# Routed-expert stage: how the Pool queue is held before its indirect gathers and accumulating scatters

A Trainium2 kernel in raw Bass, reviewed for correctness before it was run.

## The reference

~~~python
import numpy as np
import jax
import jax.numpy as jnp
def _softmax(x, axis=-1):
    return jax.nn.softmax(x, axis=axis)
def _gelu(x):
    return jax.nn.gelu(x, approximate=True)
def _silu(x):
    return jax.nn.silu(x)
def _sigmoid(x):
    return jax.nn.sigmoid(x)
def _layernorm(x, axis=-1, eps=1e-05):
    m = jnp.mean(x, axis=axis, keepdims=True)
    v = jnp.var(x, axis=axis, keepdims=True)
    return (x - m) / jnp.sqrt(v + eps)
def _scatter_add(tgt, idx, src, axis=0):
    return tgt.at[idx].add(src)
def _segment_sum(src, seg, n):
    return jax.ops.segment_sum(src, seg, n)
kernel_name = 'mk_prb_d2_jaxref_r4_3f01c6'
def setup_inputs(seed: int=0):
    np.random.seed(seed)
    _w = jnp.asarray
    def _L0_attn_setup():
        import jax, jax.numpy as jnp
        import numpy as np
        D_MODEL = 256
        D_QK = 256
        H = 16
        HEAD_DIM = D_QK // H
        V_DIM = D_MODEL // H
        B, S = (2, 512)
        key = jax.random.key(seed)
        ks = jax.random.split(key, 9)
        sd = 1.0 / np.sqrt(D_MODEL)
        return {'x': jax.random.normal(ks[0], (B, S, D_MODEL), dtype=jnp.float32), 'Wqk_w': jax.random.normal(ks[1], (2 * D_QK, D_MODEL), dtype=jnp.float32) * sd, 'Wqk_b': jax.random.normal(ks[2], (2 * D_QK,), dtype=jnp.float32) * 0.01, 'Wv_w': jax.random.normal(ks[3], (D_MODEL, D_MODEL), dtype=jnp.float32) * sd, 'Wv_b': jax.random.normal(ks[4], (D_MODEL,), dtype=jnp.float32) * 0.01, 'Wn_w': jax.random.normal(ks[5], (H, D_MODEL), dtype=jnp.float32) * sd, 'Wn_b': jax.random.normal(ks[6], (H,), dtype=jnp.float32) * 0.01, 'Wo_w': jax.random.normal(ks[7], (D_MODEL, D_MODEL), dtype=jnp.float32) * sd, 'Wo_b': jax.random.normal(ks[8], (D_MODEL,), dtype=jnp.float32) * 0.01}
    _L0_attn_in = _L0_attn_setup()
    def _L0_ffn_setup():
        import jax, jax.numpy as jnp
        import numpy as np
        E = 32
        K = 4
        H = 256
        I = 128
        B, S = (2, 512)
        T = B * S
        C = 256
        ROUTED_SCALE = 1.0
        def _silu_and_mul(gu):
            g, u = jnp.split(gu, 2, axis=-1)
            return jax.nn.silu(g) * u
        key = jax.random.key(seed)
        ks = jax.random.split(key, 6)
        s = 0.02
        return {'hidden_states': jax.random.normal(ks[0], (B, S, H), jnp.float32), 'gate_w': jax.random.normal(ks[1], (E, H), jnp.float32) * s, 'w_gate_up': jax.random.normal(ks[2], (E, H, 2 * I), jnp.float32) * s, 'w_down': jax.random.normal(ks[3], (E, I, H), jnp.float32) * s, 'shared_w_gate_up': jax.random.normal(ks[4], (H, 2 * I), jnp.float32) * s, 'shared_w_down': jax.random.normal(ks[5], (I, H), jnp.float32) * s}
    _L0_ffn_in = _L0_ffn_setup()
    def _L1_attn_setup():
        import jax, jax.numpy as jnp
        import numpy as np
        B, T, D = (4, 2048, 256)
        H = 16
        HD = D // H
        TOP_K = 64
        key = jax.random.key(seed)
        ks = jax.random.split(key, 6)
        x = jax.random.normal(ks[0], (B, T, D), dtype=jnp.float32)
        Wq = jax.random.normal(ks[1], (D, D), dtype=jnp.float32) * 0.02
        Wk = jax.random.normal(ks[2], (D, D), dtype=jnp.float32) * 0.02
        Wv = jax.random.normal(ks[3], (D, D), dtype=jnp.float32) * 0.02
        Wo = jax.random.normal(ks[4], (D, D), dtype=jnp.float32) * 0.02
        w_score = jax.random.normal(ks[5], (HD,), dtype=jnp.float32) * 0.02
        return {'x': x, 'Wq': Wq, 'Wk': Wk, 'Wv': Wv, 'Wo': Wo, 'w_score': w_score}
    _L1_attn_in = _L1_attn_setup()
    def _L1_ffn_setup():
        import jax, jax.numpy as jnp
        import numpy as np
        DIM = 256
        HIDDEN = 768
        SCALE = 1.0 / 127.0
        def _dequant(w_int, dtype):
            return w_int.astype(dtype) * jnp.asarray(SCALE, dtype)
        key = jax.random.key(seed)
        k_x, k_g, k_u, k_d = jax.random.split(key, 4)
        x = jax.random.normal(k_x, (4, 512, DIM), dtype=jnp.float32)
        w_gate = jax.random.randint(k_g, (HIDDEN, DIM), -127, 128, dtype=jnp.int32)
        w_up = jax.random.randint(k_u, (HIDDEN, DIM), -127, 128, dtype=jnp.int32)
        w_down = jax.random.randint(k_d, (DIM, HIDDEN), -127, 128, dtype=jnp.int32)
        return {'x': x, 'w_gate': w_gate, 'w_up': w_up, 'w_down': w_down}
    _L1_ffn_in = _L1_ffn_setup()
    _d = {'L0_attn_x': _L0_attn_in['x'], 'L0_attn_Wqk_w': _L0_attn_in['Wqk_w'], 'L0_attn_Wqk_b': _L0_attn_in['Wqk_b'], 'L0_attn_Wv_w': _L0_attn_in['Wv_w'], 'L0_attn_Wv_b': _L0_attn_in['Wv_b'], 'L0_attn_Wn_w': _L0_attn_in['Wn_w'], 'L0_attn_Wn_b': _L0_attn_in['Wn_b'], 'L0_attn_Wo_w': _L0_attn_in['Wo_w'], 'L0_attn_Wo_b': _L0_attn_in['Wo_b'], 'L0_ffn_gate_w': _L0_ffn_in['gate_w'], 'L0_ffn_w_gate_up': _L0_ffn_in['w_gate_up'], 'L0_ffn_w_down': _L0_ffn_in['w_down'], 'L0_ffn_shared_w_gate_up': _L0_ffn_in['shared_w_gate_up'], 'L0_ffn_shared_w_down': _L0_ffn_in['shared_w_down'], 'L1_attn_Wq': _L1_attn_in['Wq'], 'L1_attn_Wk': _L1_attn_in['Wk'], 'L1_attn_Wv': _L1_attn_in['Wv'], 'L1_attn_Wo': _L1_attn_in['Wo'], 'L1_attn_w_score': _L1_attn_in['w_score'], 'L1_ffn_w_gate': _L1_ffn_in['w_gate'], 'L1_ffn_w_up': _L1_ffn_in['w_up'], 'L1_ffn_w_down': _L1_ffn_in['w_down']}
    _x0 = _d['L0_attn_x']
    _d['L0_attn_x'] = jax.random.normal(jax.random.fold_in(jax.random.key(seed), 1), (8, 1024, 256), dtype=_x0.dtype)
    del _x0
    return _d
def reference(L0_attn_x, L0_attn_Wqk_w, L0_attn_Wqk_b, L0_attn_Wv_w, L0_attn_Wv_b, L0_attn_Wn_w, L0_attn_Wn_b, L0_attn_Wo_w, L0_attn_Wo_b, L0_ffn_gate_w, L0_ffn_w_gate_up, L0_ffn_w_down, L0_ffn_shared_w_gate_up, L0_ffn_shared_w_down, L1_attn_Wq, L1_attn_Wk, L1_attn_Wv, L1_attn_Wo, L1_attn_w_score, L1_ffn_w_gate, L1_ffn_w_up, L1_ffn_w_down):
    def _L0_attn_ref(x, Wqk_w, Wqk_b, Wv_w, Wv_b, Wn_w, Wn_b, Wo_w, Wo_b):
        import jax, jax.numpy as jnp
        import numpy as np
        D_MODEL = 256
        D_QK = 256
        H = 16
        HEAD_DIM = D_QK // H
        V_DIM = D_MODEL // H
        B, S = (2, 512)
        b, s, _ = x.shape
        qk = x @ Wqk_w.T + Wqk_b
        qk = qk.reshape(b, s, 2, H, HEAD_DIM)
        q, k = (qk[:, :, 0], qk[:, :, 1])
        v = (x @ Wv_w.T + Wv_b).reshape(b, s, H, V_DIM)
        n = jnp.exp(-(x @ Wn_w.T + Wn_b))
        kv = jnp.einsum('bshd,bsht->bshdt', k, v)
        kv = jnp.cumsum(kv, axis=1)
        out = jnp.einsum('bshd,bshdt->bsht', q, kv)
        out = n[..., None] * out
        out = out.reshape(b, s, D_MODEL)
        return out @ Wo_w.T + Wo_b
    def _L0_ffn_ref(hidden_states, gate_w, w_gate_up, w_down, shared_w_gate_up, shared_w_down):
        import jax, jax.numpy as jnp
        import numpy as np
        E = 32
        K = 4
        H = 256
        I = 128
        B, S = (2, 512)
        T = B * S
        C = 256
        ROUTED_SCALE = 1.0
        def _silu_and_mul(gu):
            g, u = jnp.split(gu, 2, axis=-1)
            return jax.nn.silu(g) * u
        b, s, h = hidden_states.shape
        x = hidden_states.reshape(-1, h)
        t = x.shape[0]
        logits = x @ gate_w.T
        probs = jax.nn.softmax(logits, axis=-1)
        topk_w, topk_idx = jax.lax.top_k(probs, K)
        topk_w = topk_w / jnp.sum(topk_w, axis=-1, keepdims=True)
        topk_w = topk_w * ROUTED_SCALE
        e_flat = topk_idx.reshape(-1)
        w_flat = topk_w.reshape(-1)
        t_flat = jnp.repeat(jnp.arange(t), K)
        order = jnp.argsort(e_flat)
        e_s, w_s, t_s = (e_flat[order], w_flat[order], t_flat[order])
        counts = jax.ops.segment_sum(jnp.ones_like(e_s), e_s, num_segments=E)
        starts = jnp.cumsum(counts) - counts
        pos = jnp.arange(t * K) - starts[e_s]
        slot = jnp.minimum(pos, C)
        buf = jnp.zeros((E, C + 1, h), x.dtype).at[e_s, slot].set(x[t_s])
        gu = jnp.einsum('ech,ehi->eci', buf[:, :C], w_gate_up)
        expert_out = jnp.einsum('eci,eih->ech', _silu_and_mul(gu), w_down)
        expert_out = jnp.pad(expert_out, ((0, 0), (0, 1), (0, 0)))
        gate = jnp.where(pos < C, w_s, 0.0)[:, None]
        routed = jnp.zeros_like(x).at[t_s].add(expert_out[e_s, slot] * gate)
        shared = _silu_and_mul(x @ shared_w_gate_up) @ shared_w_down
        return (routed + shared).reshape(b, s, h)
    def _L1_attn_ref(x, Wq, Wk, Wv, Wo, w_score):
        import jax, jax.numpy as jnp
        import numpy as np
        B, T, D = (4, 2048, 256)
        H = 16
        HD = D // H
        TOP_K = 64
        b, t, d = x.shape
        top_k = min(TOP_K, t)
        def proj(W):
            return jnp.einsum('btd,ed->bte', x, W).reshape(b, t, H, HD).transpose(0, 2, 1, 3)
        q = proj(Wq)
        k = proj(Wk)
        v = proj(Wv)
        idx_scores = jnp.einsum('bhtd,d->bht', k, w_score)
        _, top_idx = jax.lax.top_k(idx_scores, top_k)
        idx = top_idx[..., None]
        k_sparse = jnp.take_along_axis(k, idx, axis=2)
        v_sparse = jnp.take_along_axis(v, idx, axis=2)
        scale = HD ** (-0.5)
        scores = jnp.einsum('bhtd,bhkd->bhtk', q, k_sparse) * scale
        attn = jax.nn.softmax(scores, axis=-1)
        out = jnp.einsum('bhtk,bhkd->bhtd', attn, v_sparse)
        out = out.transpose(0, 2, 1, 3).reshape(b, t, d)
        return jnp.einsum('btd,ed->bte', out, Wo)
    def _L1_ffn_ref(x, w_gate, w_up, w_down):
        import jax, jax.numpy as jnp
        import numpy as np
        DIM = 256
        HIDDEN = 768
        SCALE = 1.0 / 127.0
        def _dequant(w_int, dtype):
            return w_int.astype(dtype) * jnp.asarray(SCALE, dtype)
        wg = _dequant(w_gate, x.dtype)
        wu = _dequant(w_up, x.dtype)
        wd = _dequant(w_down, x.dtype)
        gate = jnp.einsum('bsd,hd->bsh', x, wg)
        up = jnp.einsum('bsd,hd->bsh', x, wu)
        h = jax.nn.silu(gate) * up
        return jnp.einsum('bsh,dh->bsd', h, wd)
    x = L0_attn_x
    xn = _layernorm(x, axis=-1)
    x = x + _L0_attn_ref(xn, L0_attn_Wqk_w, L0_attn_Wqk_b, L0_attn_Wv_w, L0_attn_Wv_b, L0_attn_Wn_w, L0_attn_Wn_b, L0_attn_Wo_w, L0_attn_Wo_b) + _L0_ffn_ref(xn, L0_ffn_gate_w, L0_ffn_w_gate_up, L0_ffn_w_down, L0_ffn_shared_w_gate_up, L0_ffn_shared_w_down)
    xn = _layernorm(x, axis=-1)
    x = x + _L1_attn_ref(xn, L1_attn_Wq, L1_attn_Wk, L1_attn_Wv, L1_attn_Wo, L1_attn_w_score) + _L1_ffn_ref(xn, L1_ffn_w_gate, L1_ffn_w_up, L1_ffn_w_down)
    return x
_drawn_inputs = setup_inputs
def setup_inputs(seed=0):
    import zlib
    import numpy as np
    out = dict(_drawn_inputs(seed))
    spreads = {}
    factors = {'L0_attn_Wqk_b': 3.432,
     'L0_attn_Wv_b': 6.641,
     'L0_attn_Wn_b': 5.039,
     'L0_attn_Wo_b': 64.0,
     'L0_ffn_gate_w': 8.0,
     'L0_ffn_w_gate_up': 8.0,
     'L0_ffn_w_down': 8.0,
     'L0_ffn_shared_w_gate_up': 8.0,
     'L0_ffn_shared_w_down': 8.0,
     'L1_attn_Wq': 64.0,
     'L1_attn_Wk': 64.0,
     'L1_attn_Wv': 64.0,
     'L1_attn_Wo': 64.0,
     'L1_attn_w_score': 64.0}
    for name, (base, spread) in spreads.items():
        noise = np.random.default_rng([zlib.crc32(name.encode()), seed]).standard_normal(out[name].shape)
        drawn = base * np.exp(spread * noise) if base else spread * noise
        out[name] = jnp.asarray(drawn.astype(out[name].dtype))
    for name, factor in factors.items():
        out[name] = (out[name] * factor).astype(out[name].dtype)
    return out
~~~

## The kernel before

This version passed the check below.

Parts that the change does not touch are left out, as marked.

~~~python
from contextlib import ExitStack
import numpy as np
import concourse.bass as bass
from concourse import mybir
ALU = mybir.AluOpType
ACT = mybir.ActivationFunctionType
AX_X = mybir.AxisListType.X
F32 = mybir.dt.float32
BF16 = mybir.dt.bfloat16
I32 = mybir.dt.int32
P = 128
BATCH, SEQ, D = 8, 1024, 256
TOKENS = BATCH * SEQ
NT = TOKENS // P
BT = SEQ // P
KC = D // P
H, HD = 16, 16
NE, TOPE, CAP = 32, 4, 256
EPS = 1e-5
BIG = 3.0e38
PK, PV, PQ, PN, PL, PW = 0, 256, 512, 768, 784, 816
XW = D + NE
DUMP = TOKENS
ROWS = TOKENS + P
_C = {}
# ... lines 26 to 31 left out
CW = _w
# ... lines 33 to 62 left out
LN_MARKS = 15
def layernorm_stats(dve, step, x_all, ln, tile0, n):
# ... lines 65 to 73 left out
    step.wait()
    step.mark(dve.tensor_tensor(ve, ve, ln["mv"][:, 0:n, 1], ALU.add))
    step.wait()
    step.mark(dve.tensor_scalar(t.bitcast(I32), ve.bitcast(I32), 1, None, ALU.arith_shift_right))
    step.wait()
    step.mark(dve.tensor_scalar(r.bitcast(I32), t.bitcast(I32), -1, 0x5F3759DF, ALU.mult, ALU.add))
    step.wait()
    for k in range(3):
# ... lines 82 to 85 left out
        step.wait()
        last = dve.scalar_tensor_tensor(out=dst, in0=t, scalar=1.5, in1=r, op0=ALU.add, op1=ALU.mult)
        if k < 2:
            step.mark(last)
# ... lines 90 to 96 left out
def layer0_dense(nc, g, ins, dram):
    with ExitStack() as ctx:
        def sb(name, shape, dt=F32):
            return ctx.enter_context(nc.sbuf_tensor(name, shape, dt))
        def sem(name):
            return ctx.enter_context(nc.semaphore(name))
# ... lines 103 to 220 left out
        def _(pool):
# ... lines 222 to 226 left out
            def add_out_bias(n):
                pool.wait_ge(xn_done, n + 1)
                pool.tensor_tensor(x_all[:, n, :], x_all[:, n, :], bo[:, :], ALU.add).then_inc(xb_done, 1)
            pool.wait_ge(w_loaded, 16 * 7)
            pool.wait_ge(consts_ready, 1)
# ... lines 232 to 289 left out
        def _(dve):
            LN, KVQ, ROUTE = LN_MARKS, 0, 9
# ... lines 292 to 305 left out
            PER_TILE = 8
            def project(m, par):
                dve.wait_ge(kvp_done, m + 1)
                dve.tensor_tensor(k_sb[:, par, :], b_kv[:, 0:D], bproj[:, PK:PK + D], ALU.add)
                dve.tensor_tensor(vz[:, par, :, :].rearrange("p a (x e) -> p a x e", e=HD)[:, :, 0::3, :],
                                  b_kv[:, D:2 * D].rearrange("p (a x e) -> p a x e", x=2, e=HD),
                                  bproj[:, PV:PV + D].rearrange("p (a x e) -> p a x e", x=2, e=HD),
                                  ALU.add).then_inc(kv_done, 1)
                dve.wait_ge(qp_done, m + 1)
                dve.tensor_tensor(q_in[:, par, 0:304], b_q[:, 0:304], bproj[:, PQ:PW], ALU.add).then_inc(qin_done, 1)
            def route(m, par, cm, step):
                logits = q_in[:, par, 272:308]
# ... lines 318 to 325 left out
                dve.tensor_tensor(msum[:, (cm + 1) % 8, :], msum[:, cm, :], maskb[:, par, :],
                                  ALU.add).then_inc(mask_done, 1)
                dve.wait_ge(nexp_done, m + 1)
                dve.tensor_tensor(qs[:, par, :].rearrange("p (h e) -> p h e", h=H),
# ... lines 330 to 333 left out
                step.wait()
                step.mark(dve.tensor_reduce(ssum[:, :], ewm[:, :], AX_X, ALU.add))
                step.wait()
                step.mark(dve.reciprocal(rsum[:, :], ssum[:, :]))
                step.wait()
                dve.tensor_scalar(xn[:, par, D:XW], ewm[:, :], rsum[:, :], None, ALU.mult).then_inc(weights_done, 1)
            def shared_act(m, par, step):
                dve.wait_ge(tanh_done, m + 1)
                step.mark(dve.scalar_tensor_tensor(out=hg[:, :], in0=th[:, :], scalar=1.0, in1=b_tg[:, 256:384],
                                                   op0=ALU.add, op1=ALU.mult))
                step.wait()
                dve.scalar_tensor_tensor(out=hT[:, par, :], in0=hg[:, :], scalar=0.5, in1=b_tg[:, 384:512],
                                         op0=ALU.mult, op1=ALU.mult).then_inc(h_done, 1)
            def places(m):
                dve.wait_ge(pos_done, m + 1)
                dve.tensor_tensor(place[:, m, :], b_q[:, 304:336], far[:, :], ALU.add).then_inc(place_done, 1)
            def state(s, nxt):
                dve.wait_ge(s_done, s)
# ... lines 352 to 357 left out
            def residual(n):
                dve.wait_ge(xb_done, n + 1)
                dve.wait_ge(y_done, n + 1)
                dve.tensor_tensor(x_all[:, n, :], x_all[:, n, :], b_o[:, 256:512], ALU.add).then_inc(x1_done, 1)
            first = Chain(dve, dstep, fixed)
            project(0, 0)
# ... lines 364 to 430 left out
                    last = pe.transpose(b_t2[:, (2 + k) * P:(3 + k) * P], k_sb[:, par, k * P:(k + 1) * P], ident)
                last.then_inc(t2_done, 1)
            def v_pairs(par, hf):
                return vz[:, par, 4 * hf:4 * hf + 4, :].rearrange("p a (x e) -> p a x e", e=HD)[:, :, 0::3, :]
            def state(par, c):
                for k in range(KC):
                    last = pe.matmul(b_s[:, k * P:(k + 1) * P].rearrange("p (a x e) -> p a x e", x=2, e=HD),
                                     k_sb[:, par, k * P:(k + 1) * P], v_pairs(par, k),
                                     start=(c == 0 and k == 0), stop=(k == 1), skip_group_check=True)
                last.then_inc(s_done, 1)
            def head_scores(n, par):
                for j in range(4):
                    if j % 2 == 0:
                        pe.wait_ge(spread_done, 2 * n + j // 2 + 1)
                    pe.wait_ge(am_done, 4 * n + j + 1)
                    pe.matmul(b_a[j % 2][:, :], qkT[:, par, 2 + j // 2, :],
                              qbd[:, par, j // 2, 4 * (j % 2):4 * (j % 2) + 4, :], start=True,
                              stop=True).then_inc(a_done, 1)
            def attend(n, par, c):
                pe.wait_ge(am_done, 4 * n + 6)
                for hf in range(KC):
                    cols = slice(hf * P, (hf + 1) * P)
                    if c > 0:
                        pe.matmul(b_o[:, cols], sbd[:, par, hf, :], qkT[:, par, hf, :], start=True, stop=False,
                                  skip_group_check=True)
                    for eo in range(2):
                        for pr in range(4):
                            last = pe.matmul(b_o[32 * pr:32 * pr + 32, cols],
                                             vz[:, par, 4 * hf + pr, 32 * eo:32 * eo + 32],
                                             at[:, par, 8 * hf + 2 * pr + eo, :], start=(c == 0 and eo == 0),
                                             stop=(eo == 1), skip_group_check=True)
                last.then_inc(o_done, 1)
            def output(n, par):
                pe.wait_ge(oT_done, n + 1)
                for k in range(KC):
                    pe.matmul(b_o[:, 256:512], oT[:, par, k, :], wo[:, k, :], start=(k == 0), stop=False)
                pe.matmul(b_o[:, 256:512], hT[:, par, :], wsd[:, :], start=False, stop=True).then_inc(y_done, 1)
            pe.wait_ge(w_loaded, 16 * 7)
            pe.wait_ge(consts_ready, 1)
            transpose_norm(0, 0)
            project(0, 0, True)
            shared_up(0, 0)
            positions(0, 0, 0)
            def body(b, last):
                for c in range(BT):
                    n = b * BT + c
                    more = not (last and c == BT - 1)
                    par = (c + 1) % 2
                    pe.wait_ge(h_done, n + 1)
                    if more:
                        transpose_norm(n + 1, par)
                    transpose_qk(n, c % 2)
                    if c > 0:
                        pe.wait_ge(sbd_done, b * (BT - 1) + c)
                    if c < BT - 1:
                        state(c % 2, c)
                    if more:
                        project(n + 1, par, False)
                    head_scores(n, c % 2)
                    if more:
                        shared_up(n + 1, par)
                    attend(n, c % 2, c)
                    if more:
                        positions(n + 1, par, (c + 1) % 8)
                    output(n, c % 2)
            batches(pe, body)
def wait(eng, sem, value):
    if not isinstance(value, int) or value > 0:
        eng.wait_ge(sem, value)
def expert_slots(nc, g, dram):
    with ExitStack() as ctx:
        def sb(name, shape, dt=F32):
            return ctx.enter_context(nc.sbuf_tensor(name, shape, dt))
        def sem(name):
            return ctx.enter_context(nc.semaphore(name))
        cst, place, slot_rows = g["cst"], g["place"], g["slot_rows"]
        banks = g["banks"]
        place_i = sb("place_i", [P, NT, NE], I32)
        part_i = sb("part_i", [P, NT, NE], I32)
        lo = sb("lo", [P, NT, NE], BF16)
        hi = sb("hi", [P, NT, NE], BF16)
        iota_b = sb("iota_b", [P, 16], BF16)
        hot_hi = sb("hot_hi", [P, 2, NE, 16], BF16)
        hot_lo = sb("hot_lo", [P, 2, NE, 16], BF16)
        carry = sb("carry", [P, 2, 2, NE, 16], BF16)
        own = sb("own", [P, 4, 2, 8, 16])
        parts = sb("parts", [P, 4, 2, 16])
        table = sb("table", [P, 4, 16])
        slots_t = sb("slots_t", [2 * NE, P])
        empty = sb("empty", [P, 2 * NE])
        digits_done = sem("digits_done")
        hot_hi_done = sem("hot_hi_done")
        hot_lo_done = sem("hot_lo_done")
        carry_done = sem("carry_done")
        slots_done = sem("slots_done")
        own_done = sem("own_done")
        table_done = sem("table_done")
        table_moved = sem("table_moved")
        turned = sem("turned")
        rows_done = sem("rows_done")
        bstep = sem("bstep")
        block = ctx.enter_context(nc.Block())
        partc = cst[:, _C["part"][0]:_C["part"][1]]
        tile1 = _C["tile1"][0]
        ediag = cst[:, _C["ediag"][0]:_C["ediag"][1]]
        slots_v = dram["slots"].rearrange("(g q l) -> q g l", g=4, q=P)
        slots_back = dram["slots"].rearrange("(e s) -> e s", s=P)
        def tiles(eng, body):
            body(0, True)
            with eng.Fori(1, NT // 2) as i:
                body(i, False)
        @block.vector
        def _(dve):
            step = Chain(dve, bstep)
            step.mark(dve.tensor_scalar(place_i[:, :, :], place[:, :, :], float(CAP), None, ALU.min))
            dve.tensor_copy(iota_b[:, :], cst[:, _C["iota16"][0]:_C["iota16"][1]])
            step.wait()
            step.mark(dve.tensor_scalar(part_i[:, :, :], place_i[:, :, :], 4, None, ALU.arith_shift_right))
            step.wait()
            step.mark(dve.tensor_copy(hi[:, :, :], part_i[:, :, :]))
            step.mark(dve.tensor_scalar(place_i[:, :, :], place_i[:, :, :], 15, None, ALU.bitwise_and))
            step.wait()
            dve.tensor_copy(lo[:, :, :], place_i[:, :, :]).then_inc(digits_done, 1)
            dve.wait_ge(digits_done, 1)
            fixed = step.k
            def body(i, first):
                for par in range(2):
                    t = i * 2 + par
                    wait(dve, slots_done, t - 1)
                    dve.tensor_tensor(hot_lo[:, par, :, :], bcast(lo[:, t, :], 2, 16), bcast(iota_b[:, :], 1, NE),
                                      ALU.is_equal).then_inc(hot_lo_done, 1)
                    dve.tensor_tensor(hot_hi[:, par, :, :], bcast(hi[:, t, :], 2, 16), bcast(iota_b[:, :], 1, NE),
                                      ALU.is_equal).then_inc(hot_hi_done, 1)
                    dve.wait_ge(hot_lo_done, t + 1)
                    dve.tensor_scalar(carry[:, par, 0, :, :], hot_lo[:, par, :, :], partc, None, ALU.mult)
                    dve.tensor_scalar(carry[:, par, 1, :, :], hot_lo[:, par, :, :], cst[:, bass.ds(t + tile1, 1)],
                                      None, ALU.mult).then_inc(carry_done, 1)
            tiles(dve, body)
            step = Chain(dve, bstep, fixed)
            dve.wait_ge(slots_done, NT)
            for gr in range(4):
                last = dve.tensor_tensor(own[:, gr, :, :, :],
                                         banks[gr][:, 0:256].rearrange("p (x e l) -> p x e l", x=2, e=8),
                                         bcast(bcast(ediag, 2, 16), 1, 2), ALU.mult)
            step.mark(last)
            step.wait()
            for gr in range(4):
                last = dve.tensor_reduce(parts[:, gr, :, :], own[:, gr, :, :, :].rearrange("p x e l -> p x l e"), AX_X,
                                         ALU.add)
            step.mark(last)
            step.wait()
            step.mark(dve.scalar_tensor_tensor(out=table[:, :, :], in0=parts[:, :, 1, :], scalar=float(P),
                                               in1=parts[:, :, 0, :], op0=ALU.mult, op1=ALU.add))
            step.wait()
            dve.tensor_scalar(table[:, :, :], table[:, :, :], float(-P), None, ALU.add).then_inc(table_done, 1)
            dve.wait_ge(turned, 1)
            step.mark(dve.tensor_scalar(empty[:, :], banks[4][:, 0:2 * NE], 0.0,
                                        cst[:, _C["dump"][0]:_C["dump"][1]], ALU.is_lt, ALU.mult))
            step.wait()
            dve.tensor_tensor(slot_rows[:, :], banks[4][:, 0:2 * NE], empty[:, :], ALU.add).then_inc(rows_done, 1)
            dve.wait_ge(rows_done, 1)
        @block.tensor
        def _(pe):
            def body(i, first):
                for par in range(2):
                    t = i * 2 + par
                    pe.wait_ge(hot_hi_done, t + 1)
                    pe.wait_ge(carry_done, t + 1)
                    for gr in range(4):
                        last = pe.matmul(banks[gr][:, 0:256].rearrange("p (x e l) -> p x e l", x=2, e=8),
                                         hot_hi[:, par, 8 * gr:8 * gr + 8, :], carry[:, par, :, 8 * gr:8 * gr + 8, :],
                                         start=(first and par == 0), stop=False, skip_group_check=True)
                    last.then_inc(slots_done, 1)
            tiles(pe, body)
            pe.wait_ge(table_moved, 32)
            pe.transpose(banks[4][:, 0:2 * NE], slots_t[:, :],
                         cst[0:2 * NE, _C["ident"][0]:_C["ident"][0] + 2 * NE]).then_inc(turned, 1)
        @block.sync
        def _(sp):
            sp.wait_ge(table_done, 1)
            with nc.allow_non_contiguous_dma("slot table in 64-byte runs"):
                sp.dma_start(slots_v, table[:, :, :]).then_inc(table_moved, 16)
            sp.wait_ge(table_moved, 16)
            sp.dma_start(slots_t[:, :], slots_back).then_inc(table_moved, 16)
EU = 4
def routed_experts(nc, g, ins, dram):
    with ExitStack() as ctx:
        def sb(name, shape, dt=F32):
            return ctx.enter_context(nc.sbuf_tensor(name, shape, dt))
        def sem(name):
            return ctx.enter_context(nc.semaphore(name))
        cst, slot_rows = g["cst"], g["slot_rows"]
        wup = sb("wup", [P, EU, KC, D])
        wdn = sb("wdn", [P, EU, D])
        rows_now = sb("rows_now", [P, EU, 2], I32)
        xe = sb("xe", [P, EU, 2, XW])
        xeT = sb("xeT", [P, 2, KC, 2 * P])
        silu = sb("silu", [P, 2 * P])
        hT = sb("ehT", [P, 2, 2 * P])
        ye = sb("ye", [P, EU, 2, D])
        b_x, b_u, b_y = g["banks"][0:2], g["banks"][2:4], g["banks"][4:6]
        w_loaded = [sem(f"expert_w{k}") for k in range(EU)]
        x_loaded = [sem(f"expert_x{k}") for k in range(EU)]
        index_done = sem("index_done")
        turned = sem("xe_turned")
        xeT_done = sem("xeT_done")
        up_done = sem("up_done")
        silu_done = sem("silu_done")
        h_done = sem("eh_done")
        down_done = sem("down_done")
        ye_done = sem("ye_done")
        added = sem("added")
        block = ctx.enter_context(nc.Block())
        ident = cst[:, _C["ident"][0]:_C["ident"][1]]
        wup_v = ins["wup"].rearrange("e (k p) n -> e p k n", p=P)
        def experts(eng, body):
            body(0, True, False)
            with eng.Fori(1, NE // EU - 1) as i:
                body(i, False, False)
            body(NE // EU - 1, False, True)
        @block.sync
        def _(sp):
            def body(i, first, last):
                for k in range(EU):
                    e = i * EU + k
                    wait(sp, down_done, e - EU + 1)
                    sp.dma_start(wup[:, k, :, :], wup_v[e]).then_inc(w_loaded[k], 16)
                    sp.dma_start(wdn[:, k, :], ins["wdn"][e]).then_inc(w_loaded[k], 16)
            experts(sp, body)
        @block.gpsimd
        def _(pool):
            def gather(e, k):
                wait(pool, ye_done, e - EU + 1)
                pool.tensor_copy(rows_now[:, k, :], slot_rows[:, bass.ds(e * 2, 2)]).then_inc(index_done, 1)
                pool.wait_ge(index_done, e + 1)
                pool.wait_ge(index_done, 1)
                for hf in range(2):
                    pool.indirect_dma_start(out=xe[:, k, hf, :], out_offset=None, in_=dram["xrows"],
                                            in_offset=bass.IndirectOffsetOnAxis(ap=rows_now[:, k, hf:hf + 1], axis=0),
                                            bounds_check=ROWS - 1, oob_is_err=False).then_inc(x_loaded[k], 16)
            def add(e, k):
                pool.wait_ge(ye_done, e + 1)
                wait(pool, added, 32 * e)
                pool.wait_ge(index_done, 1)
                for hf in range(2):
                    pool.indirect_dma_start(out=dram["x1"], in_=ye[:, k, hf, :], in_offset=None,
                                            out_offset=bass.IndirectOffsetOnAxis(ap=rows_now[:, k, hf:hf + 1], axis=0),
                                            bounds_check=ROWS - 1, oob_is_err=True,
                                            compute_op=ALU.add).then_inc(added, 16)
            gather(0, 0)
            gather(1, 1)
            def body(i, first, last):
                for k in range(EU):
                    e = i * EU + k
                    if not (last and k >= EU - 2):
                        if not (first and k < 2):
                            wait(pool, added, 32 * (e - 1))
                        gather(e + 2, (k + 2) % EU)
                    add(e, k)
            experts(pool, body)
            pool.wait_ge(added, 32 * NE)
        @block.scalar
        def _(act):
            def body(i, first, last):
                for k in range(EU):
                    e = i * EU + k
                    par = k % 2
                    act.wait_ge(turned, e + 1)
                    wait(act, up_done, e - 1)
                    act.copy(xeT[:, par, :, :], b_x[par][:, :].rearrange("p (k t) -> p k t", k=KC))\
                       .then_inc(xeT_done, 1)
                    act.wait_ge(up_done, e + 1)
                    wait(act, h_done, e)
                    act.activation(silu[:, :], b_u[par][:, 0:256], ACT.Silu).then_inc(silu_done, 1)
            experts(act, body)
        @block.vector
        def _(dve):
            def body(i, first, last):
                for k in range(EU):
                    e = i * EU + k
                    par = k % 2
                    dve.wait_ge(silu_done, e + 1)
                    wait(dve, down_done, e - 1)
                    dve.tensor_tensor(hT[:, par, :], silu[:, :], b_u[par][:, 256:512], ALU.mult).then_inc(h_done, 1)
                    dve.wait_ge(down_done, e + 1)
                    wait(dve, added, 32 * (e - EU + 1))
                    for hf in range(2):
                        last_op = dve.tensor_scalar(ye[:, k, hf, :], b_y[par][:, hf * D:(hf + 1) * D],
                                                    xe[:, k, hf, bass.ds(e + D, 1)], None, ALU.mult)
                    last_op.then_inc(ye_done, 1)
            experts(dve, body)
        @block.tensor
        def _(pe):
            def body(i, first, last):
                def turn(j, k):
                    e = (i + j) * EU + k
                    par = k % 2
                    pe.wait_ge(x_loaded[k], (i + j) * 32 + 32)
                    wait(pe, xeT_done, e - 1)
                    for kc in range(KC):
                        for hf in range(2):
                            op = pe.transpose(b_x[par][:, (2 * kc + hf) * P:(2 * kc + hf + 1) * P],
                                              xe[:, k, hf, kc * P:(kc + 1) * P], ident)
                    op.then_inc(turned, 1)
                def up(e, k):
                    par = k % 2
                    pe.wait_ge(xeT_done, e + 1)
                    pe.wait_ge(w_loaded[k], i * 32 + 32)
                    wait(pe, h_done, e - 1)
                    for gu in range(2):
                        for kc in range(KC):
                            op = pe.matmul(b_u[par][:, gu * 256:gu * 256 + 256], wup[:, k, kc, gu * P:(gu + 1) * P],
                                           xeT[:, par, kc, :], start=(kc == 0), stop=(kc == KC - 1))
                    op.then_inc(up_done, 1)
                def down(e, k):
                    par = k % 2
                    pe.wait_ge(h_done, e + 1)
                    wait(pe, ye_done, e - 1)
                    for hf in range(2):
                        op = pe.matmul(b_y[par][:, hf * D:(hf + 1) * D], hT[:, par, hf * P:(hf + 1) * P], wdn[:, k, :],
                                       start=True, stop=True)
                    op.then_inc(down_done, 1)
                if first:
                    turn(0, 0)
                for k in range(EU):
                    e = i * EU + k
                    if k < EU - 1:
                        turn(0, k + 1)
                    elif not last:
                        turn(1, 0)
                    up(e, k)
                    down(e, k)
            experts(pe, body)
ST = 4
NS = NT // ST
HID = 768
MC = HID // P
INT_SCALE = 1.0 / 127.0
TOPK = 64
NPAIR = BATCH * H // 2
def layer1_project(nc, g, ins, dram):
    with ExitStack() as ctx:
        def sb(name, shape, dt=F32):
            return ctx.enter_context(nc.sbuf_tensor(name, shape, dt))
        def sem(name):
            return ctx.enter_context(nc.semaphore(name))
        cst, x_all, xnT, ln = g["cst"], g["x_all"], g["xnT_all"], g["ln"]
        wkv = sb("wkv", [P, KC, 2 * D])
        wsc = sb("wsc", [P, HD])
        wprod = sb("wprod", [P, KC, D])
        widx = sb("widx", [P, KC, H])
        xn = sb("xn1", [P, 2, D])
        xst = sb("xst", [P, 2, KC, 512])
        kv_row = sb("kv_row", [P, 2, 2 * D])
        score = sb("score", [H, 2, 512])
        b_t, b_kv, b_i = g["banks"][0:2], g["banks"][2:4], g["banks"][4:6]
        w_loaded = sem("w1_loaded")
        x_loaded = sem("x1_loaded")
        ln_done = sem("ln1_done")
        widx_done = sem("widx_done")
        xn_done = sem("xn1_done")
        turned = sem("xn1_turned")
        kept = sem("xnT_kept")
        xnT_done = sem("xnT1_done")
        kvp_done = sem("kvp1_done")
        kv_done = sem("kv1_done")
        kv_stored = [sem("kv_stored0"), sem("kv_stored1")]
        idx_done = sem("idx_done")
        score_done = sem("score_done")
        score_stored = [sem("score_stored0"), sem("score_stored1")]
        dstep = sem("d1step")
        block = ctx.enter_context(nc.Block())
        ident = cst[:, _C["ident"][0]:_C["ident"][1]]
        x1_v = dram["x1"][0:TOKENS, :].rearrange("(b c p) d -> b p c d", p=P, c=BT)
        kv_v = dram["kvrows"].rearrange("(t p h) e -> t p (h e)", p=P, h=H)
        score_v = dram["scores"].rearrange("(b h) (s t) -> b s h t", h=H, t=512)
        def batches(eng, body):
            body(0, True)
            with eng.Fori(1, BATCH) as b:
                body(b, False)
        @block.sync
        def _(sp):
            sp.dma_start(x_all[:, 0:BT, :], x1_v[0]).then_inc(x_loaded, 16)
            sp.dma_start(wkv[:, :, :], ins["wkv1"].rearrange("(k p) n -> p k n", p=P)).then_inc(w_loaded, 16)
            sp.dma_start(wsc[:, :], ins["wsc"]).then_inc(w_loaded, 16)
            for b in range(1, BATCH):
                sp.wait_ge(x_loaded, 16 * b)
                sp.dma_start(x_all[:, b * BT:(b + 1) * BT, :], x1_v[b]).then_inc(x_loaded, 16)
            def body(b, first):
                for c in range(BT):
                    n = b * BT + c
                    sp.wait_ge(kv_done, n + 1)
                    sp.dma_start(kv_v[n], kv_row[:, c % 2, :]).then_inc(kv_stored[c % 2], 16)
                    if c % ST == ST - 1:
                        sp.wait_ge(score_done, 2 * b + c // ST + 1)
                        sp.dma_start(score_v[b, c // ST], score[:, c // ST, :]).then_inc(score_stored[c // ST], 16)
            batches(sp, body)
            for par in range(2):
                sp.wait_ge(kv_stored[par], 16 * NT // 2)
                sp.wait_ge(score_stored[par], 16 * BATCH)
        @block.scalar
        def _(act):
            def body(b, first):
                act.wait_ge(ln_done, b + 1)
                for c in range(BT):
                    n = b * BT + c
                    wait(act, turned, n - 1)
                    act.activation(xn[:, c % 2, :], x_all[:, n, :], ACT.Identity, bias=ln["nmr"][:, bass.ds(n, 1)],
                                   scale=ln["rstd"][:, bass.ds(n, 1)]).then_inc(xn_done, 1)
                    if c > 0:
                        put(b, c - 1)
                    if c == ST:
                        put_score(b, 0)
                put(b, BT - 1)
                put_score(b, 1)
            def put(b, c):
                act.wait_ge(turned, b * BT + c + 1)
                if c % ST == 0:
                    wait(act, kept, b * 2 + c // ST - 1)
                act.copy(xst[:, c // ST, :, (c % ST) * P:(c % ST + 1) * P],
                         b_t[c % 2][:, 0:256].rearrange("p (k t) -> p k t", k=KC)).then_inc(xnT_done, 1)
            def put_score(b, s):
                act.wait_ge(idx_done, 2 * b + s + 1)
                wait(act, score_stored[s], 16 * b)
                act.copy(score[:, s, :], b_i[s][0:H, :]).then_inc(score_done, 1)
            batches(act, body)
        @block.gpsimd
        def _(pool):
            def body(b, first):
                for s in range(2):
                    pool.wait_ge(xnT_done, b * BT + (s + 1) * ST)
                    pool.tensor_copy(xnT[:, :, bass.ds((2 * b + s) * 512, 512)], xst[:, s, :, :]).then_inc(kept, 1)
            batches(pool, body)
        @block.vector
        def _(dve):
            step = Chain(dve, dstep)
            dve.wait_ge(x_loaded, 16)
            layernorm_stats(dve, step, x_all, ln, 0, BT).then_inc(ln_done, 1)
            dve.wait_ge(w_loaded, 32)
            step.mark(dve.tensor_tensor(wprod[:, :, :].rearrange("p k (h e) -> p k h e", e=HD),
                                        wkv[:, :, 0:D].rearrange("p k (h e) -> p k h e", e=HD),
                                        bcast(bcast(wsc[:, :], 1, H), 1, KC), ALU.mult))
            step.wait()
            dve.tensor_reduce(widx[:, :, :], wprod[:, :, :].rearrange("p k (h e) -> p k h e", e=HD), AX_X,
                              ALU.add).then_inc(widx_done, 1)
            fixed = step.k
            def body(b, first):
# ... lines 878 to 925 left out
def layer1_ffn_and_keys(nc, g, ins, dram):
    with ExitStack() as ctx:
        def sb(name, shape, dt=F32):
            return ctx.enter_context(nc.sbuf_tensor(name, shape, dt))
        def sem(name):
            return ctx.enter_context(nc.semaphore(name))
# ... lines 932 to 993 left out
        def _(dve):
# ... lines 995 to 1005 left out
            for k in range(2):
                op = dve.tensor_scalar(key_row[:, k * TOPK:(k + 1) * TOPK], pickedf[:, :], float(H),
                                       cst[:, _C["keybase"][0]:_C["keybase"][1]], ALU.mult, ALU.add)
            op.then_inc(key_row_done, 1)
            dve.wait_ge(key_turned, 1)
# ... lines 1011 to 1013 left out
            def body(i, first):
                for s in range(2):
                    for m in range(MC):
# ... lines 1017 to 1021 left out
                        if m in (2, 4) and not (first and s == 0):
                            add(i, s, m // 2 - 1)
            def add(i, s, hf):
                t = 2 * i + s - 1
                dve.wait_ge(y_done, 2 * t + hf + 1)
                rows = x_all[:, bass.ds(t * ST + 2 * hf, 2), :]
                dve.tensor_tensor(rows, rows, b_y[hf][:, :].rearrange("p (c n) -> p c n", c=2), ALU.add)\
                   .then_inc(x_done, 1)
            supertiles(dve, body)
            for hf in range(2):
                add(NS // 2, 0, hf)
        @block.tensor
        def _(pe):
# ... lines 1035 to 1066 left out
def layer1_attention(nc, g, ins, out):
    with ExitStack() as ctx:
        def sb(name, shape, dt=F32):
            return ctx.enter_context(nc.sbuf_tensor(name, shape, dt))
        def sem(name):
            return ctx.enter_context(nc.semaphore(name))
# ... lines 1073 to 1134 left out
        def _(pool):
# ... lines 1136 to 1138 left out
            for par in range(2):
                pool.tensor_scalar(vb[:, par, :, 16], vb[:, par, :, 16], low, None, ALU.add)
                pool.tensor_scalar(vb[:, par, :, 33], vb[:, par, :, 33], high, None, ALU.add)
            def body(i, first, last):
                for par in range(2):
# ... lines 1144 to 1198 left out
        def _(dve):
# ... lines 1200 to 1225 left out
            def residual(n):
                dve.wait_ge(wo_done, n + 1)
                dve.tensor_tensor(x_all[:, n, :], x_all[:, n, :], b_w[:, 0:256], ALU.add).then_inc(out_done, 1)
            spread_keys(0, 0)
            for k in range(2):
# ... lines 1231 to 1318 left out
def layers(nc, ins, out):
    with ExitStack() as ctx:
        def sb(name, shape, dt=F32):
            return ctx.enter_context(nc.sbuf_tensor(name, shape, dt))
        g = {"cst": sb("csts", [P, CW]), "x_all": sb("x_all", [P, NT, D]), "slot_rows": sb("slot_rows", [P, 2 * NE], I32),
# ... lines 1324 to 1326 left out
             "banks": [ctx.enter_context(nc.psum_tensor(f"bank{i}", [P, 512], F32)) for i in range(8)]}
        dram = {"xrows": nc.dram_tensor("xrows", (ROWS, XW), F32).ap(),
                "x1": nc.dram_tensor("x1_sum", (ROWS, D), F32).ap(),
                "slots": nc.dram_tensor("slot_table", (NE * CAP,), F32).ap(),
                "kvrows": nc.dram_tensor("kvrows", (TOKENS * H, 2 * HD), F32).ap(),
                "scores": nc.dram_tensor("key_scores", (BATCH * H, SEQ), F32).ap()}
        with ExitStack() as c0:
            g["place"] = c0.enter_context(nc.sbuf_tensor("place", [P, NT, NE], F32))
# ... lines 1335 to 1342 left out
def kernel(**inputs):
# ... lines 1344 to 1349 left out
    arrays = {
# ... lines 1351 to 1353 left out
        "bproj": np.tile(np.concatenate(biases), (P, 1)),
        "wo": a["L0_attn_Wo_w"].T,
        "bo": np.tile(a["L0_attn_Wo_b"], (P, 1)),
# ... lines 1357 to 1361 left out
        "wsc": np.tile(a["L1_attn_w_score"], (P, 1)),
# ... lines 1363 to 1370 left out
    for name, v in arrays.items():
        v = np.ascontiguousarray(v)
        feed["in_" + name] = v
        ins[name] = nc.dram_tensor("in_" + name, v.shape, mybir.dt.from_np(v.dtype), kind="ExternalInput").ap()
    out = nc.dram_tensor("out", (BATCH, SEQ, D), F32, kind="ExternalOutput").ap()
# ... lines 1376 to 1379 left out
~~~

## The change

Before each pair of indirect DMAs, the Pool queue should have passed its real semaphore waits with an engine instruction standing between those waits and the DMA. The change drops the second, always-true `pool.wait_ge(index_done, 1)` and issues a one-column Pool add, `hold()`, in its place. The add reads column 0 of a small scratch tensor `held` and writes column 1, so it never depends on its own result. The scratch is zeroed once at the start of the stage and waited for through `held_done`.

~~~diff
--- before.py
+++ after.py
@@ -627,8 +627,10 @@
         xeT = sb("xeT", [P, 2, KC, 2 * P])
         silu = sb("silu", [P, 2 * P])
         hT = sb("ehT", [P, 2, 2 * P])
         ye = sb("ye", [P, EU, 2, D])
+        held = sb("held", [P, 2])
+        held_done = sem("held_done")
         b_x, b_u, b_y = g["banks"][0:2], g["banks"][2:4], g["banks"][4:6]
         w_loaded = [sem(f"expert_w{k}") for k in range(EU)]
         x_loaded = [sem(f"expert_x{k}") for k in range(EU)]
         index_done = sem("index_done")
@@ -658,21 +660,25 @@
                     sp.dma_start(wdn[:, k, :], ins["wdn"][e]).then_inc(w_loaded[k], 16)
             experts(sp, body)
         @block.gpsimd
         def _(pool):
+            def hold():
+                pool.tensor_tensor(held[:, 1:2], held[:, 0:1], held[:, 0:1], ALU.add)
+            pool.memset(held[:, :], 0.0).then_inc(held_done, 1)
+            pool.wait_ge(held_done, 1)
             def gather(e, k):
                 wait(pool, ye_done, e - EU + 1)
                 pool.tensor_copy(rows_now[:, k, :], slot_rows[:, bass.ds(e * 2, 2)]).then_inc(index_done, 1)
                 pool.wait_ge(index_done, e + 1)
-                pool.wait_ge(index_done, 1)
+                hold()
                 for hf in range(2):
                     pool.indirect_dma_start(out=xe[:, k, hf, :], out_offset=None, in_=dram["xrows"],
                                             in_offset=bass.IndirectOffsetOnAxis(ap=rows_now[:, k, hf:hf + 1], axis=0),
                                             bounds_check=ROWS - 1, oob_is_err=False).then_inc(x_loaded[k], 16)
             def add(e, k):
                 pool.wait_ge(ye_done, e + 1)
                 wait(pool, added, 32 * e)
-                pool.wait_ge(index_done, 1)
+                hold()
                 for hf in range(2):
                     pool.indirect_dma_start(out=dram["x1"], in_=ye[:, k, hf, :], in_offset=None,
                                             out_offset=bass.IndirectOffsetOnAxis(ap=rows_now[:, k, hf:hf + 1], axis=0),
                                             bounds_check=ROWS - 1, oob_is_err=True,
~~~

## The check

The check is the build for the chip, then a run in the instruction-level simulator with its race detector on. The run must end, and the outputs must be finite and agree with the reference within bounds. The ways it can end:

A. it passes
B. a data race: two accesses to the same memory (SBUF, PSUM or DRAM) that nothing orders, a PSUM bank conflict among them
C. a semaphore race: a wait that different increments can meet, or an increment or clear that is not ordered with a wait and can change what the wait sees
D. deadlock or hang: instructions wait on each other for ever, whether the build finds the cycle, the simulator stops, or the run times out
E. NaN or inf turns up in an output or on the way
F. wrong values: finite, but they differ from the reference by more than the check allows
G. a read of memory that was never written or still holds another tile's data, or an access out of bounds
H. the build refuses the kernel: no space, an operand or instruction that the hardware rules do not allow, or a check of the builder such as low-precision accumulation
I. the chip stops the program with an error

## The review, before the run

**The removed wait.** `pool.wait_ge(index_done, 1)` was already implied. In `gather` it follows `pool.wait_ge(index_done, e + 1)`. In `add` the same expert's gather has passed that wait earlier on the same queue. Removing it therefore takes away no ordering edge.

**`rows_now`.** Pool writes it with `tensor_copy(...).then_inc(index_done, 1)`, and `wait_ge(index_done, e + 1)` still precedes the DMA that reads it. There is one increment per expert, 32 in all, and the wait values run 1 to 32.
- Reuse: `gather(e+2)` writes slot (k+2)%4, last used by expert e-2.
- `wait(pool, added, 32 * (e - 1))` means the scatters of experts 0 to e-2 have landed. Safe.

**`xe`.** `gather(e+2)` waits for `ye_done` at e-1, so DVE has finished expert e-2, the previous user of the slot. PE's transposes of that expert came before through `turned`, `xeT_done` and the later stages. Safe.

**`ye` and `x1`.** `add(e)` waits for `ye_done` at e+1 and `added` at 32·e, both before `hold()`. Scatter pairs remain serial across experts. The last `pool.wait_ge(added, 32 * NE)` expects 1024, and 32 experts × 2 DMAs × 16 gives 1024. Safe.

**If a wait is folded into the next instruction.** It now lands on the add instead of the DMA. The skill's GPSIMD page places software descriptor generation on the Q7 cores, and its PSUM page calls the GpSimd queue strict FIFO. The indirect DMA therefore stays behind the held add. The DMA reads nothing the add writes, so it does not need the add's completion.

**`held` initialisation.** `memset(held[:, :], 0.0)` covers both columns, and `held_done` reaches 1 before the first `hold()`. The read of column 0 is ordered and sees zeros. No later instruction writes column 0, so there is no read-after-write or write-after-read between holds.

**Write-after-write on `held[:, 1:2]`: least trusted.** `hold()` carries no increment. It runs 32 times in `gather` and 32 times in `add`, 64 writes to the same column from one engine.
- The waits between two holds concern `index_done`, `ye_done` and `added`. The `index_done` wait in each gather does cover holds issued before its `tensor_copy`, if completion on the queue is in order.
- A hold in `gather(e+2)` followed by the one in `add(e)` has no Pool completion between them. That pair rests on in-order execution.
- Each Q7 core rewrites only its own 16 partitions and nobody reads the column, so the stale-read hazard across cores does not arise.
- The passing code already has unsynchronised same-engine rewrites on PE: the `slots_done` matmuls of tiles t-1 and t hit the same banks. It also relies on in-order completion on DVE, where the unmarked `iota_b` copy is covered by a later increment.
- A strict detector could still flag the Pool pair.

**Stage end.** The final hold has no semaphore of its own. `expert_slots` closes with `dve.wait_ge(rows_done, 1)`, which suggests the block exit may not cover an unobserved engine write. By offset, `held` sits 36,896 bytes into the stage's allocation. `layer1_project`'s own buffers total 24,768 bytes, so they alone do not reach it from the same base. A later tensor might, long afterwards. This is a secondary doubt.

**Stage start.** `held` reuses bytes of `expert_slots`. The neighbouring `ye` already did so and passed.

**Legality and space.** The add is fp32 [128, 1], SBUF only, with both inputs at the same start partition. The cost is 8 bytes per partition before padding and one semaphore. Numerics and DMA order are unchanged.

**Deadlock.** `hold()` waits on nothing new, and `held_done` is incremented by the memset just before its wait.

Chances: A 58%, B 35%, C 2%, D 1%, E 0.5%, F 1%, G 1%, H 1%, I 0.5%.

Forecast: A

## The result

The version failed with a data race.

~~~text
RaceCondition: Single-core race (core 0)
WRITE(held) without proper synchronization with prior op WRITE(held) which is Pool instruction #214, but this WRITE is only synchronized with Pool instructions through #213.
Prior Instruction I-3464 :  PL TensorTensor wait:S[index_done]>=3 out=[dt.float32@held_set+1:[[2, 128], [1, 1]]] in=[dt.float32@held_set:[[2, 128], [1, 1]], dt.float32@held_set:[[2, 128], [1, 1]]] op=AluOpType.add 
Current Instruction I-3472 :  PL TensorTensor wait:S[ye_done]>=1 out=[dt.float32@held_set+1:[[2, 128], [1, 1]]] in=[dt.float32@held_set:[[2, 128], [1, 1]], dt.float32@held_set:[[2, 128], [1, 1]]] op=AluOpType.add 
~~~

## The repair

A later version passed the same check. Against the failing version:

~~~diff
--- before.py
+++ after.py
@@ -622,19 +622,19 @@
         cst, slot_rows = g["cst"], g["slot_rows"]
         wup = sb("wup", [P, EU, KC, D])
         wdn = sb("wdn", [P, EU, D])
         rows_now = sb("rows_now", [P, EU, 2], I32)
         xe = sb("xe", [P, EU, 2, XW])
         xeT = sb("xeT", [P, 2, KC, 2 * P])
         silu = sb("silu", [P, 2 * P])
         hT = sb("ehT", [P, 2, 2 * P])
         ye = sb("ye", [P, EU, 2, D])
-        held = sb("held", [P, 2])
+        held = sb("held", [P, 2 * EU + 1])
         held_done = sem("held_done")
         b_x, b_u, b_y = g["banks"][0:2], g["banks"][2:4], g["banks"][4:6]
         w_loaded = [sem(f"expert_w{k}") for k in range(EU)]
         x_loaded = [sem(f"expert_x{k}") for k in range(EU)]
         index_done = sem("index_done")
         turned = sem("xe_turned")
         xeT_done = sem("xeT_done")
         up_done = sem("up_done")
         silu_done = sem("silu_done")
@@ -655,35 +655,35 @@
             def body(i, first, last):
                 for k in range(EU):
                     e = i * EU + k
                     wait(sp, down_done, e - EU + 1)
                     sp.dma_start(wup[:, k, :, :], wup_v[e]).then_inc(w_loaded[k], 16)
                     sp.dma_start(wdn[:, k, :], ins["wdn"][e]).then_inc(w_loaded[k], 16)
             experts(sp, body)
         @block.gpsimd
         def _(pool):
-            def hold():
-                pool.tensor_tensor(held[:, 1:2], held[:, 0:1], held[:, 0:1], ALU.add)
+            def hold(j):
+                pool.tensor_tensor(held[:, j + 1:j + 2], held[:, 0:1], held[:, 0:1], ALU.add)
             pool.memset(held[:, :], 0.0).then_inc(held_done, 1)
             pool.wait_ge(held_done, 1)
             def gather(e, k):
                 wait(pool, ye_done, e - EU + 1)
                 pool.tensor_copy(rows_now[:, k, :], slot_rows[:, bass.ds(e * 2, 2)]).then_inc(index_done, 1)
                 pool.wait_ge(index_done, e + 1)
-                hold()
+                hold(k)
                 for hf in range(2):
                     pool.indirect_dma_start(out=xe[:, k, hf, :], out_offset=None, in_=dram["xrows"],
                                             in_offset=bass.IndirectOffsetOnAxis(ap=rows_now[:, k, hf:hf + 1], axis=0),
                                             bounds_check=ROWS - 1, oob_is_err=False).then_inc(x_loaded[k], 16)
             def add(e, k):
                 pool.wait_ge(ye_done, e + 1)
                 wait(pool, added, 32 * e)
-                hold()
+                hold(EU + k)
                 for hf in range(2):
                     pool.indirect_dma_start(out=dram["x1"], in_=ye[:, k, hf, :], in_offset=None,
                                             out_offset=bass.IndirectOffsetOnAxis(ap=rows_now[:, k, hf:hf + 1], axis=0),
                                             bounds_check=ROWS - 1, oob_is_err=True,
                                             compute_op=ALU.add).then_inc(added, 16)
             gather(0, 0)
             gather(1, 1)
             def body(i, first, last):
                 for k in range(EU):
~~~

## Which parts matter

Each of these was run through the same check:

- only the part of the repair at lines 631 to 631 (from `held = sb("held", [P, 2])`) of the failing version: failed with a data race, as before
- the repair without its part at lines 631 to 631 (from `held = sb("held", [P, 2])`) of the failing version: was refused by the build ("IndexError: slice (Some(2), Some(3), None) for dimension 1 is out of range [0, 2] for [128, 2] /   line 662, in routed_experts: @block.gpsimd /   line 687, in _: gather(1, 1)")

## Why

**The fault.** In the failing version every hold writes the same bytes and announces nothing:

`pool.tensor_tensor(held[:, 1:2], held[:, 0:1], held[:, 0:1], ALU.add)`

There is no `.then_inc`, so, as the message suggests, the checker counts a hold as finished once a later Pool increment has been waited for. In `gather` such an increment comes with the next `tensor_copy(...).then_inc(index_done, 1)` and its wait. In `add` no Pool increment comes before the hold.

**The trip in the message.** The Pool queue runs these in order:
1. `gather(0, 0)` waits for `index_done` at 1, then holds.
2. `gather(1, 1)` copies, waits for 2, then holds. The awaited copy comes after the first hold, so the first hold is covered.
3. `body(0, True, False)` with k = 0 calls `gather(2, 2)`. It copies, waits for 3, then holds. This is the prior instruction, with `wait:S[index_done]>=3`.
4. `add(0, 0)` waits for `ye_done` at 1. `wait(pool, added, 32 * e)` has value 0, so `wait` emits nothing. Then it holds. This is the current instruction, with `wait:S[ye_done]>=1`.

At step 4 the newest Pool completion known to the queue is the copy of `gather(2, 2)`, which the wait for 3 observed. That fits "through #213", with the hold that follows it being #214.

The `ye_done` wait adds nothing newer. The DVE's first increment depends on the PE work for expert 0. In PE order that work comes after `turn(0, 0)` and `turn(0, 1)`, which need the gathers of experts 0 and 1 but not of expert 2.

Two writes to column 1 therefore stand with nothing ordering them that the checker counts. The earlier hold pairs, steps 1 to 2 and 2 to 3, were not the ones reported, which fits their being covered by the next copy.

**The repair.** `hold(j)` writes column j + 1. Gathers use `hold(k)`, columns 1 to 4, and adds use `hold(EU + k)`, columns 5 to 8. The hold of `gather(2, 2)` writes column 3 and that of `add(0, 0)` writes column 5, so the reported overlap is gone.

Reuse of a column is properly ordered:
- A gather column returns four experts later, after at least one newer copy has been waited for.
- `add(e)` and `add(e + 4)` have the copy of `gather(e + 3)` and its wait between them.
- The last adds, 28 to 31, write four different columns. Their predecessors, the adds of 24 to 27, are covered by the copies of gathers 27 to 30.

So the repair removes the race by the checker's own rule. It does not merely hide it.

**Which lines count.** Widening `held` to `2 * EU + 1` alone left the data race, because every hold still wrote column 1. The per-slot columns without the widening were refused at `gather(1,1)`: `hold(1)` slices 2 to 3 of a tensor with two columns. The distinct columns are the cure, and the widening is the room they need. The memset and the `held_done` wait are unchanged apart from the memset's width.

**Not settled.** The report names one pair, so it does not say which later pairs would also have been flagged. The pairs `add(29)` to `add(30)` and `add(30)` to `add(31)` have no gather between them. They do have a wait on `added` between them, for DMAs issued after the earlier hold, and whether the checker counts that was not run. No run shows whether the hold serves its purpose ahead of the indirect DMAs.

## On a chip

Only the checker objects, as far as the code shows: both writes store 0 + 0 into a column that nothing reads, so either order leaves the same bytes. The Trainium skill's GPSIMD page adds that each Q7 core starts its share of the next instruction after finishing its share of the last and serves only its own 16 partitions.

## The review in hindsight

The review found the exact pair: "A hold in `gather(e+2)` followed by the one in `add(e)` has no Pool completion between them." It then forecast A, with B at 35%.

The step that went wrong is the appeal to precedent: "The passing code already has unsynchronised same-engine rewrites on PE". What passes for accumulating matmuls on PE need not pass for plain Pool writes; the review allowed as much with "A strict detector could still flag the Pool pair", yet gave A the larger share. The second precedent does not help either: the DVE `iota_b` copy is covered by a later increment that is waited for, which is exactly what this pair lacks.

Two printed DVE rewrites pointed the other way, though their waits also guard reads. The DVE rewrites `table` in place only after `step.wait()`. It reuses `hot_lo` only after an earlier trip's `dve.wait_ge(hot_lo_done, t + 1)`.

"nobody reads the column, so the stale-read hazard across cores does not arise" speaks to harm on a chip. The race detector reported two writes to the same bytes that it did not count as ordered, although nothing reads them.

The remark that the `index_done` wait covers earlier holds agrees with the report and with the repair's pass, and it would explain why the reported pair is a gather followed by an add.

## What to carry to other kernels

When a Pool instruction is added only for its place in the queue, treat its output like any other buffer: list each write to those bytes and find the awaited increment or an explicit drain between consecutive ones. A same-engine rewrite with no observed completion between was reported as a race here, although the value was constant and never read. Rotating over columns passed here, where a later increment of that engine has been waited for before each column returns; check that for each column. Enlarging the buffer without changing which column is written left the race as it was.
